# Deeper input buffering and relocated image stores in the norm stage, plus full chunk unrolling and a new PE issue order in the scan stage

A Trainium2 kernel in raw Bass, reviewed for correctness before it was run.

## The reference

~~~python
import numpy as np
import jax
import jax.numpy as jnp
def _softmax(x, axis=-1):
    return jax.nn.softmax(x, axis=axis)
def _gelu(x):
    return jax.nn.gelu(x, approximate=True)
def _silu(x):
    return jax.nn.silu(x)
def _sigmoid(x):
    return jax.nn.sigmoid(x)
def _layernorm(x, axis=-1, eps=1e-05):
    m = jnp.mean(x, axis=axis, keepdims=True)
    v = jnp.var(x, axis=axis, keepdims=True)
    return (x - m) / jnp.sqrt(v + eps)
def _scatter_add(tgt, idx, src, axis=0):
    return tgt.at[idx].add(src)
def _segment_sum(src, seg, n):
    return jax.ops.segment_sum(src, seg, n)
kernel_name = 'mk_seq_preln_d1_jaxref_r4_48d2ce'
def setup_inputs(seed: int=0):
    np.random.seed(seed)
    _w = jnp.asarray
    def _L0_attn_setup():
        import jax, jax.numpy as jnp
        import numpy as np
        B, L, D_MODEL = (4, 512, 256)
        D_INNER = 2 * D_MODEL
        D_STATE = 64
        D_CONV = 4
        DT_RANK = D_MODEL // 16
        def _mamba_block(x, ln_w, ln_b, W_in, conv_w, conv_b, W_xproj, W_dt, b_dt, A_log, D, W_out):
            residual = x
            mu = jnp.mean(x, axis=-1, keepdims=True)
            var = jnp.mean(jnp.square(x - mu), axis=-1, keepdims=True)
            xn = (x - mu) * jax.lax.rsqrt(var + 1e-05) * ln_w + ln_b
            xz = xn @ W_in
            xi, z = jnp.split(xz, 2, axis=-1)
            xc = jnp.transpose(xi, (0, 2, 1))
            xc = jax.lax.conv_general_dilated(xc, conv_w, window_strides=(1,), padding=[(D_CONV - 1, 0)], feature_group_count=D_INNER, dimension_numbers=('NCH', 'OIH', 'NCH'))
            xc = jnp.transpose(xc, (0, 2, 1)) + conv_b
            u = jax.nn.silu(xc)
            x_dbl = u @ W_xproj
            dt_r = x_dbl[..., :DT_RANK]
            Bm = x_dbl[..., DT_RANK:DT_RANK + D_STATE]
            Cm = x_dbl[..., DT_RANK + D_STATE:]
            delta = jax.nn.softplus(dt_r @ W_dt + b_dt)
            A = -jnp.exp(A_log)
            def step(h, inputs):
                d_t, B_t, C_t, u_t = inputs
                dA = jnp.exp(d_t[:, :, None] * A)
                h = h * dA + (d_t * u_t)[:, :, None] * B_t[:, None, :]
                y_t = jnp.einsum('bdn,bn->bd', h, C_t)
                return (h, y_t)
            h0 = jnp.zeros((x.shape[0], D_INNER, D_STATE), x.dtype)
            seq = (jnp.transpose(delta, (1, 0, 2)), jnp.transpose(Bm, (1, 0, 2)), jnp.transpose(Cm, (1, 0, 2)), jnp.transpose(u, (1, 0, 2)))
            _, ys = jax.lax.scan(step, h0, seq)
            y = jnp.transpose(ys, (1, 0, 2)) + u * D
            y = y * jax.nn.silu(z)
            out = y @ W_out
            return residual + out
        key = jax.random.key(seed)
        ks = jax.random.split(key, 10)
        inp = {}
        inp['x'] = jax.random.normal(ks[0], (B, L, D_MODEL), dtype=jnp.float32)
        inp['ln_w'] = jnp.ones((D_MODEL,), jnp.float32)
        inp['ln_b'] = jnp.zeros((D_MODEL,), jnp.float32)
        inp['W_in'] = jax.random.normal(ks[1], (D_MODEL, 2 * D_INNER), jnp.float32) / np.sqrt(D_MODEL)
        inp['conv_w'] = jax.random.normal(ks[2], (D_INNER, 1, D_CONV), jnp.float32) / np.sqrt(D_CONV)
        inp['conv_b'] = jax.random.normal(ks[3], (D_INNER,), jnp.float32) * 0.01
        inp['W_xproj'] = jax.random.normal(ks[4], (D_INNER, DT_RANK + 2 * D_STATE), jnp.float32) / np.sqrt(D_INNER)
        inp['W_dt'] = jax.random.normal(ks[5], (DT_RANK, D_INNER), jnp.float32) / np.sqrt(DT_RANK)
        inp['b_dt'] = jax.random.normal(ks[6], (D_INNER,), jnp.float32) * 0.1 - 4.0
        inp['A_log'] = jnp.log(jnp.broadcast_to(jnp.arange(1, D_STATE + 1, dtype=jnp.float32), (D_INNER, D_STATE)))
        inp['D'] = jnp.ones((D_INNER,), jnp.float32)
        inp['W_out'] = jax.random.normal(ks[7], (D_INNER, D_MODEL), jnp.float32) / np.sqrt(D_INNER)
        return inp
    _L0_attn_in = _L0_attn_setup()
    def _L0_ffn_setup():
        import jax, jax.numpy as jnp
        import numpy as np
        DIM = 256
        HIDDEN = 768
        SCALE = 1.0 / 127.0
        def _dequant(w_int, dtype):
            return w_int.astype(dtype) * jnp.asarray(SCALE, dtype)
        key = jax.random.key(seed)
        k_x, k_g, k_u, k_d = jax.random.split(key, 4)
        x = jax.random.normal(k_x, (4, 512, DIM), dtype=jnp.float32)
        w_gate = jax.random.randint(k_g, (HIDDEN, DIM), -127, 128, dtype=jnp.int32)
        w_up = jax.random.randint(k_u, (HIDDEN, DIM), -127, 128, dtype=jnp.int32)
        w_down = jax.random.randint(k_d, (DIM, HIDDEN), -127, 128, dtype=jnp.int32)
        return {'x': x, 'w_gate': w_gate, 'w_up': w_up, 'w_down': w_down}
    _L0_ffn_in = _L0_ffn_setup()
    _d = {'L0_attn_x': _L0_attn_in['x'], 'L0_attn_ln_w': _L0_attn_in['ln_w'], 'L0_attn_ln_b': _L0_attn_in['ln_b'], 'L0_attn_W_in': _L0_attn_in['W_in'], 'L0_attn_conv_w': _L0_attn_in['conv_w'], 'L0_attn_conv_b': _L0_attn_in['conv_b'], 'L0_attn_W_xproj': _L0_attn_in['W_xproj'], 'L0_attn_W_dt': _L0_attn_in['W_dt'], 'L0_attn_b_dt': _L0_attn_in['b_dt'], 'L0_attn_A_log': _L0_attn_in['A_log'], 'L0_attn_D': _L0_attn_in['D'], 'L0_attn_W_out': _L0_attn_in['W_out'], 'L0_ffn_w_gate': _L0_ffn_in['w_gate'], 'L0_ffn_w_up': _L0_ffn_in['w_up'], 'L0_ffn_w_down': _L0_ffn_in['w_down']}
    _x0 = _d['L0_attn_x']
    _d['L0_attn_x'] = jax.random.normal(jax.random.fold_in(jax.random.key(seed), 1), (4, 2048, 256), dtype=_x0.dtype)
    del _x0
    return _d
def reference(L0_attn_x, L0_attn_ln_w, L0_attn_ln_b, L0_attn_W_in, L0_attn_conv_w, L0_attn_conv_b, L0_attn_W_xproj, L0_attn_W_dt, L0_attn_b_dt, L0_attn_A_log, L0_attn_D, L0_attn_W_out, L0_ffn_w_gate, L0_ffn_w_up, L0_ffn_w_down):
    def _L0_attn_ref(x, ln_w, ln_b, W_in, conv_w, conv_b, W_xproj, W_dt, b_dt, A_log, D, W_out):
        import jax, jax.numpy as jnp
        import numpy as np
        B, L, D_MODEL = (4, 512, 256)
        D_INNER = 2 * D_MODEL
        D_STATE = 64
        D_CONV = 4
        DT_RANK = D_MODEL // 16
        def _mamba_block(x, ln_w, ln_b, W_in, conv_w, conv_b, W_xproj, W_dt, b_dt, A_log, D, W_out):
            residual = x
            mu = jnp.mean(x, axis=-1, keepdims=True)
            var = jnp.mean(jnp.square(x - mu), axis=-1, keepdims=True)
            xn = (x - mu) * jax.lax.rsqrt(var + 1e-05) * ln_w + ln_b
            xz = xn @ W_in
            xi, z = jnp.split(xz, 2, axis=-1)
            xc = jnp.transpose(xi, (0, 2, 1))
            xc = jax.lax.conv_general_dilated(xc, conv_w, window_strides=(1,), padding=[(D_CONV - 1, 0)], feature_group_count=D_INNER, dimension_numbers=('NCH', 'OIH', 'NCH'))
            xc = jnp.transpose(xc, (0, 2, 1)) + conv_b
            u = jax.nn.silu(xc)
            x_dbl = u @ W_xproj
            dt_r = x_dbl[..., :DT_RANK]
            Bm = x_dbl[..., DT_RANK:DT_RANK + D_STATE]
            Cm = x_dbl[..., DT_RANK + D_STATE:]
            delta = jax.nn.softplus(dt_r @ W_dt + b_dt)
            A = -jnp.exp(A_log)
            def step(h, inputs):
                d_t, B_t, C_t, u_t = inputs
                dA = jnp.exp(d_t[:, :, None] * A)
                h = h * dA + (d_t * u_t)[:, :, None] * B_t[:, None, :]
                y_t = jnp.einsum('bdn,bn->bd', h, C_t)
                return (h, y_t)
            h0 = jnp.zeros((x.shape[0], D_INNER, D_STATE), x.dtype)
            seq = (jnp.transpose(delta, (1, 0, 2)), jnp.transpose(Bm, (1, 0, 2)), jnp.transpose(Cm, (1, 0, 2)), jnp.transpose(u, (1, 0, 2)))
            _, ys = jax.lax.scan(step, h0, seq)
            y = jnp.transpose(ys, (1, 0, 2)) + u * D
            y = y * jax.nn.silu(z)
            out = y @ W_out
            return residual + out
        return _mamba_block(x, ln_w, ln_b, W_in, conv_w, conv_b, W_xproj, W_dt, b_dt, A_log, D, W_out)
    def _L0_ffn_ref(x, w_gate, w_up, w_down):
        import jax, jax.numpy as jnp
        import numpy as np
        DIM = 256
        HIDDEN = 768
        SCALE = 1.0 / 127.0
        def _dequant(w_int, dtype):
            return w_int.astype(dtype) * jnp.asarray(SCALE, dtype)
        wg = _dequant(w_gate, x.dtype)
        wu = _dequant(w_up, x.dtype)
        wd = _dequant(w_down, x.dtype)
        gate = jnp.einsum('bsd,hd->bsh', x, wg)
        up = jnp.einsum('bsd,hd->bsh', x, wu)
        h = jax.nn.silu(gate) * up
        return jnp.einsum('bsh,dh->bsd', h, wd)
    x = L0_attn_x
    x = x + _L0_attn_ref(_layernorm(x, axis=-1), L0_attn_ln_w, L0_attn_ln_b, L0_attn_W_in, L0_attn_conv_w, L0_attn_conv_b, L0_attn_W_xproj, L0_attn_W_dt, L0_attn_b_dt, L0_attn_A_log, L0_attn_D, L0_attn_W_out)
    x = x + _L0_ffn_ref(_layernorm(x, axis=-1), L0_ffn_w_gate, L0_ffn_w_up, L0_ffn_w_down)
    return x
_drawn_inputs = setup_inputs
def setup_inputs(seed=0):
    import zlib
    import numpy as np
    out = dict(_drawn_inputs(seed))
    spreads = {'L0_attn_ln_w': (1.0, 0.2), 'L0_attn_ln_b': (0.0, 0.1), 'L0_attn_D': (1.0, 0.2)}
    factors = {'L0_attn_conv_b': 21.421,
     'L0_attn_b_dt': 200.0,
     'L0_attn_W_xproj': 8.0,
     'L0_attn_W_dt': 8.0,
     'L0_attn_A_log': 8.0}
    for name, (base, spread) in spreads.items():
        noise = np.random.default_rng([zlib.crc32(name.encode()), seed]).standard_normal(out[name].shape)
        drawn = base * np.exp(spread * noise) if base else spread * noise
        out[name] = jnp.asarray(drawn.astype(out[name].dtype))
    for name, factor in factors.items():
        out[name] = (out[name] * factor).astype(out[name].dtype)
    return out
~~~

## The kernel before

This version passed the check below.

Parts that the change does not touch are left out, as marked.

~~~python
from contextlib import ExitStack
import concourse.bass as bass
from concourse import mybir
ALU = mybir.AluOpType
ACT = mybir.ActivationFunctionType
F32 = mybir.dt.float32
BF16 = mybir.dt.bfloat16
I32 = mybir.dt.int32
P = 128
BATCH, SEQ, DM = 4, 2048, 256
DI, NS, RANK, TAPS = 512, 64, 16, 4
HID = 768
TOK = BATCH * SEQ
EPS = 1e-5
WSCALE = 1.0 / 127.0
TW = 512
NT = TOK // TW
TPB = SEQ // TW
SUB = TW // P
KD = DM // P
MI = DI // P
MH = HID // P
N_TURNS = 3 * KD * MH
CH = 256
NB = TOK // CH
CPB = SEQ // CH
NG = DI // P
PAIRS = P // 2
QUADS = PAIRS // 4
SEG = CH + 1
COMBOS = [(i, j) for j in range(3) for i in range(3) if i + j < 4]
WSTEPS = 8
WIN = 2 * WSTEPS
SETS = CH // 16
DIRECT = [4, 6, 7, 10, 11, 14, 17, 20, 22, 26, 29, 31]
COPIED = [n for n in range(2 * QUADS) if n not in DIRECT]
U_BANKS = 3
COPIES = 4
RING = 4
LAG = 2
FIRST_C = 3
WINDOW_QUAD = 2
UNROLL = 4
Y_QUAD = 1
def turned_from(n):
    w, r = n // (KD * MH), n % (KD * MH)
    if w < 2:
        k, m = r // MH, r % MH
        return w, m * DM + k * P
    m, k = r // KD, r % KD
    return w, k * HID + m * P
def norm_stage(nc, d, xnT):
    with ExitStack() as ctx:
        def sb(name, shape, dt=F32):
            return ctx.enter_context(nc.sbuf_tensor(name, shape, dt))
        def sem(name):
            return ctx.enter_context(nc.semaphore(name))
        x = sb("n_x", [P, 2, SUB, DM])
        xa = sb("n_xa", [P, 2, SUB, DM])
        xn = sb("n_xn", [P, 2, SUB, DM])
        res = sb("n_res", [P, 2, SUB, DM])
        stats = sb("n_stats", [P, 2, 2, SUB, 6])
        mv = sb("n_mv", [P, 2, 2, SUB, 2])
        veps = sb("n_veps", [P, 2, 2, SUB])
        rstd = sb("n_rstd", [P, 2, 2, SUB])
        half = sb("n_half", [P, SUB])
        spare = sb("n_spare", [P, 1])
        ident = sb("n_ident", [P, P])
        lnw = sb("n_lnw", [P, KD])
        lnb = sb("n_lnb", [P, KD])
        a = sb("n_a", [P, MI, NS])
        a_split = sb("n_a_split", [P, 3, MI, NS], BF16)
        zeros = sb("n_zeros", [P, PAIRS * P // 2])
        raw = sb("n_raw", [P, 3, MH * DM], I32)
        w_bf = sb("n_w_bf", [P, 3, MH * DM], BF16)
        w_t = sb("n_w_t", [P, N_TURNS * P], BF16)
        ident_bf = sb("n_ident_bf", [P, P], BF16)
        turn_bank = ctx.enter_context(nc.psum_tensor("n_turn", [P, 2, 8 * P], BF16))
        tr = ctx.enter_context(nc.psum_tensor("n_tr", [P, 2, KD, TW], F32))
        x_loaded = [sem("x_loaded0"), sem("x_loaded1")]
        par_loaded = sem("par_loaded")
        consts = sem("consts")
        stats_done = sem("stats_done")
        mv_done = sem("mv_done")
        veps_done = sem("veps_done")
        rstd_done = sem("rstd_done")
        xa_done = sem("xa_done")
        xn_done = sem("xn_done")
        res_done = sem("res_done")
        res_stored = [sem("res_stored0"), sem("res_stored1")]
        tr_done = sem("tr_done")
        tr_read = sem("tr_read")
        a_loaded, a_exp, a_step = sem("a_loaded"), sem("a_exp"), sem("a_step")
        zeroed, image_zero = sem("zeroed"), sem("image_zero")
        parts_stored, placed = sem("parts_stored"), sem("placed")
        raw_loaded, w_cast, w_turned, w_read = sem("raw_loaded"), sem("w_cast"), sem("w_turned"), sem("w_read")
        w_t_stored = sem("w_t_stored")
        block = ctx.enter_context(nc.Block())
        xv = d["x"].rearrange("(i s p) c -> i p s c", s=SUB, p=P)
        rv = d["res"].rearrange("(i s p) c -> i p s c", s=SUB, p=P)
        @block.sync
        def _(sp):
            sp.dma_start(a[:, :, :], d["A_log"].rearrange("(m p) n -> p m n", p=P)).then_inc(a_loaded, 16)
            sp.dma_start(lnw[:, :], d["ln_w"].rearrange("(k p) -> p k", p=P), allow_slow_non_contiguous=True).then_inc(par_loaded, 16)
            sp.dma_start(lnb[:, :], d["ln_b"].rearrange("(k p) -> p k", p=P), allow_slow_non_contiguous=True).then_inc(par_loaded, 16)
            for w, name in enumerate(("w_gate", "w_up")):
                sp.dma_start(raw[:, w].rearrange("p (m c) -> p m c", c=DM),
                             d[name].rearrange("(m p) c -> p m c", p=P)).then_inc(raw_loaded, 16)
            sp.dma_start(raw[:, 2].rearrange("p (k h) -> p k h", h=HID),
                         d["w_down"].rearrange("(k p) h -> p k h", p=P)).then_inc(raw_loaded, 16)
            with sp.Fori(0, NT // 2) as j:
                for s in range(2):
                    sp.wait_ge(res_done, j * 2 + s + 1)
                    sp.dma_start(x[:, s], xv[j * 2 + s]).then_inc(x_loaded[s], 16)
        @block.vector
        def _(dve):
            def layernorm(j, s, k, src, dst, done):
                i = j * 2 + s
                for g in range(SUB):
                    nc.vector.bn_stats(stats[:, s, k, g, :], src[:, s, g, :]).then_inc(stats_done, 1)
                n = j * 16 + k * 8 + s * 4
                dve.wait_ge(stats_done, n + 4)
                nc.vector.memset(spare[:, 0:1], 0.0)
                for g in range(SUB):
                    nc.vector.bn_aggr(mv[:, s, k, g, :], stats[:, s, k, g, :]).then_inc(mv_done, 1)
                dve.wait_ge(mv_done, n + 4)
                nc.vector.tensor_scalar(veps[:, s, k, :], mv[:, s, k, :, 1], EPS, None, ALU.add).then_inc(veps_done, 1)
            def scaled(j, s, k, src, dst, done):
                dve.wait_ge(rstd_done, j * 4 + k * 2 + s + 1)
                for g in range(SUB):
                    nc.vector.tensor_scalar(dst[:, s, g, :], src[:, s, g, :], mv[:, s, k, g, 0:1],
                                            rstd[:, s, k, g:g + 1], ALU.subtract, ALU.mult).then_inc(done, 1)
            count = [0]
            def a_steps(ins):
                count[0] += 1
                ins.then_inc(a_step, 1)
                dve.wait_ge(a_step, count[0])
            dve.wait_ge(a_exp, 1)
            a_steps(nc.vector.tensor_scalar(a[:, :, :], a[:, :, :], -1.0, -3.0e38, ALU.mult, ALU.max))
            a_steps(nc.vector.tensor_copy(a_split[:, 0], a[:, :, :]))
            a_steps(nc.vector.tensor_tensor(a[:, :, :], a[:, :, :], a_split[:, 0], ALU.subtract))
            a_steps(nc.vector.tensor_copy(a_split[:, 1], a[:, :, :]))
            a_steps(nc.vector.tensor_tensor(a_split[:, 2], a[:, :, :], a_split[:, 1], ALU.subtract))
            dve.wait_ge(consts, 3)
            nc.vector.tensor_copy(ident_bf[:, :], ident[:, :]).then_inc(w_cast, 1)
            dve.wait_ge(raw_loaded, 48)
            nc.vector.tensor_copy(w_bf[:, :, :], raw[:, :, :]).then_inc(w_cast, 1)
            with dve.Fori(0, NT // 2) as j:
                for s in range(2):
                    dve.wait_ge(x_loaded[s], j * 16 + 16)
                    layernorm(j, s, 0, x, xa, xa_done)
                for s in range(2):
                    dve.wait_ge(res_done, j * 2 + s + 1)
                    scaled(j, s, 0, x, xa, xa_done)
                for s in range(2):
                    dve.wait_ge(xa_done, j * 8 + s * 4 + 4)
                    layernorm(j, s, 1, xa, xn, xn_done)
                for s in range(2):
                    dve.wait_ge(tr_done, j * 2 + s + 1)
                    scaled(j, s, 1, xa, xn, xn_done)
        @block.gpsimd
        def _(pool):
            nc.gpsimd.memset(half[:, :], -0.5).then_inc(consts, 1)
            nc.gpsimd.memset(ident[:, :], 0.0).then_inc(consts, 1)
            pool.wait_ge(consts, 2)
            nc.gpsimd.affine_select(out=ident[:, :], in_=ident[:, :], compare_op=ALU.not_equal, fill=1.0, base=0,
                                    pattern=[[-1, P]], channel_multiplier=1).then_inc(consts, 1)
            nc.gpsimd.memset(zeros[:, :], 0.0).then_inc(zeroed, 1)
            pool.sem_inc(res_done, 2)
            with pool.Fori(0, NT // 2) as j:
                for k in range(2):
                    for s in range(2):
                        pool.wait_ge(veps_done, j * 4 + k * 2 + s + 1)
                        nc.gpsimd.tensor_tensor(rstd[:, s, k, :], veps[:, s, k, :], half[:, :],
                                                ALU.pow).then_inc(rstd_done, 1)
                for s in range(2):
                    pool.wait_ge(xn_done, j * 8 + s * 4 + 4)
                    pool.wait_ge(res_stored[s], j * 16 + 16)
                    nc.gpsimd.tensor_tensor(res[:, s], x[:, s], xa[:, s], ALU.add).then_inc(res_done, 1)
        @block.tensor
        def _(pe):
            pe.wait_ge(w_cast, 2)
            for n in range(N_TURNS):
                if n % 4 == 0 and n >= 8:
                    pe.wait_ge(w_read, n // 4 - 1)
                w, at = turned_from(n)
                last = nc.tensor.transpose(turn_bank[:, n // 4 % 2, n % 4 * P:(n % 4 + 1) * P], w_bf[:, w, at:at + P],
                                           ident_bf[:, :])
                if n % 4 == 3:
                    last.then_inc(w_turned, 1)
            pe.wait_ge(consts, 3)
            pe.sem_inc(tr_done, 2)
            with pe.Fori(0, NT // 2) as j:
                for s in range(2):
                    pe.wait_ge(xn_done, j * 8 + s * 4 + 4)
                    pe.wait_ge(tr_read, j * 4 + s * 2 + 2)
                    for k in range(KD):
                        for g in range(SUB):
                            last = nc.tensor.transpose(tr[:, s, k, g * P:(g + 1) * P],
                                                       xn[:, s, g, k * P:(k + 1) * P], ident[:, :])
                    last.then_inc(tr_done, 1)
        @block.scalar
        def _(act):
# ... lines 204 to 208 left out
            act.wait_ge(zeroed, 1)
            for g in range(NG):
                act.dma_start(d["a_image"][g], zeros[:, :].bitcast(BF16)).then_inc(image_zero, 16)
            act.wait_ge(a_step, 5)
            for k in range(3):
                act.dma_start(d["a_parts"][k].rearrange("(m p) n -> p m n", p=P),
                              a_split[:, k]).then_inc(parts_stored, 16)
            for q in range(N_TURNS // 4):
                act.wait_ge(w_turned, q + 1)
                nc.scalar.activation(w_t[:, q * 4 * P:(q + 1) * 4 * P], turn_bank[:, q % 2, 0:4 * P], ACT.Identity
                                     ).then_inc(w_read, 1)
            act.wait_ge(w_read, N_TURNS // 4)
            act.dma_start(d["w_turned"], w_t[:, :]).then_inc(w_t_stored, 16)
            act.wait_ge(parts_stored, 48)
            act.wait_ge(image_zero, 16 * NG)
            row = PAIRS * P
            image = d["a_image"].tensor
            for g in range(NG):
                for c, (i, _) in enumerate(COMBOS):
                    for h in range(2):
                        dst = bass.AP(image, (g * P + c * 16 + 8 * h) * row + NS * h,
                                      [[row + 8 * P, 8], [P, 8], [1, NS]])
                        src = d["a_parts"][i, g * P + 64 * h:g * P + 64 * h + 64, :].rearrange("(k s) n -> k s n", k=8)
                        act.dma_start(dst, src).then_inc(placed, 16)
            act.wait_ge(par_loaded, 32)
            with act.Fori(0, NT // 2) as j:
                for s in range(2):
                    act.wait_ge(tr_done, j * 2 + s + 3)
                    for k in range(KD):
                        nc.scalar.activation(xnT[:, k, bass.ds((j * 2 + s) * TW, TW)], tr[:, s, k, :], ACT.Identity,
                                             bias=lnb[:, k:k + 1], scale=lnw[:, k:k + 1]).then_inc(tr_read, 1)
                    act.wait_ge(res_done, j * 2 + s + 3)
                    act.dma_start(rv[j * 2 + s], res[:, s]).then_inc(res_stored[s], 16)
            for s in range(2):
                act.wait_ge(res_stored[s], 16 * (NT // 2 + 1))
            act.wait_ge(w_t_stored, 16)
            act.wait_ge(placed, 16 * NG * len(COMBOS) * 2)
def project_stage(nc, d, xnT):
    with ExitStack() as ctx:
        def sb(name, shape, dt=F32):
            return ctx.enter_context(nc.sbuf_tensor(name, shape, dt))
        def sem(name):
            return ctx.enter_context(nc.semaphore(name))
        w_in = sb("p_w_in", [P, KD, 2 * DI])
        w_x = sb("p_w_x", [P, MI, RANK + 4 * NS])
        w_dt = sb("p_w_dt", [RANK, DI])
        conv_w = sb("p_conv_w", [P, MI, TAPS])
        conv_b = sb("p_conv_b", [P, MI])
        b_dt = sb("p_b_dt", [P, MI])
# ... lines 258 to 271 left out
        in_bank = ctx.enter_context(nc.psum_tensor("p_in", [P, 4, TW], F32))
        bk_bank = ctx.enter_context(nc.psum_tensor("p_bk", [P, 4, TW], F32))
# ... lines 274 to 300 left out
        block = ctx.enter_context(nc.Block())
        def over_tiles(eng, step):
            def batch(b, last):
                for c in range(TPB):
# ... lines 305 to 313 left out
        def _(sp):
# ... lines 315 to 317 left out
            for r in range(4):
                at, frm = RANK + NS * r, RANK + NS * (r // 2)
                sp.dma_start(w_x[:, :, at:at + NS], wx[:, :, frm:frm + NS]).then_inc(weights, 16)
            sp.dma_start(w_dt[:, :], d["W_dt"]).then_inc(weights, 16)
            sp.dma_start(conv_w[:, :, :], d["conv_w"].rearrange("(m p) o k -> p m (o k)", p=P)).then_inc(weights, 16)
# ... lines 323 to 331 left out
            def back_stores(i, c, b):
                sp.wait_ge(back_read, i * 7 + 10)
                sp.dma_start(d["B"][:, bass.ds(i * TW, TW)], bc[:, c % 2, 0, :]).then_inc(bc_stored[c % 2], 16)
                sp.wait_ge(d3_done, i + 2)
                sp.dma_start(d["C"][:, bass.ds(i * TW, TW)], bc[:, c % 2, 1, :]).then_inc(bc_stored[c % 2], 16)
                for k in range(3):
                    sp.dma_start(tile_of(d["dparts"][k], i), dparts[:, k]).then_inc(dparts_stored, 16)
# ... lines 339 to 347 left out
            for s in range(2):
                sp.wait_ge(u_stored[s], 16 * (NT // 2 + 1))
                sp.wait_ge(sz_stored[s], 16 * (NT // 2 + 1))
                sp.wait_ge(bc_stored[s], 32 * (NT // 2 + 1))
            sp.wait_ge(dparts_stored, 48 * (NT + 1))
            sp.wait_ge(uparts_stored, 48 * (NT + 1))
        @block.tensor
        def _(pe):
# ... lines 356 to 436 left out
        def _(dve):
# ... lines 438 to 440 left out
            def front(i, c, b):
                dve.wait_ge(xi_free, i + 1)
                for k in range(TAPS):
                    for m in range(MI):
# ... lines 445 to 449 left out
                        else:
                            dve.wait_ge(conv_step, i * 12 + (k - 1) * 4 + m + 1)
                            nc.vector.scalar_tensor_tensor(
                                out=acc[:, m, :], in0=tap, scalar=wk, in1=acc[:, m, :], op0=ALU.mult,
                                op1=ALU.add).then_inc(conv_step if k < TAPS - 1 else conv_done, 1)
                dve.wait_ge(conv_done, i * 4 + 4)
                if c + 1 < TPB:
# ... lines 457 to 459 left out
            def softplus(i):
                dve.wait_ge(exp_done, i + 1)
                dve.wait_ge(d3_done, i + 1)
                nc.vector.tensor_scalar(w1[:, :, :], ex[:, :, :], 1.0, None, ALU.add).then_inc(w1_done, 1)
                dve.wait_ge(w1_done, i + 1)
                nc.vector.scalar_tensor_tensor(out=ex[:, :, :], in0=w1[:, :, :], scalar=1.0, in1=ex[:, :, :],
# ... lines 466 to 470 left out
                nc.vector.scalar_tensor_tensor(out=lw[:, :, :], in0=v[:, :, :], scalar=0.0, in1=lw[:, :, :],
                                               op0=ALU.max, op1=ALU.add).then_inc(delta_done, 1)
            def split(i):
                for src, rest, parts, stored, first, whole, one, left, two in (
# ... lines 475 to 477 left out
                    dve.wait_ge(stored, i * 48 + 48)
                    nc.vector.tensor_copy(parts[:, 0], src[:, :, :]).then_inc(one, 1)
                    dve.wait_ge(one, i + 1)
                    if rest is du_rest:
                        dve.wait_ge(u3_done, i + 1)
                    nc.vector.tensor_tensor(rest[:, :, :], src[:, :, :], parts[:, 0], ALU.subtract).then_inc(left, 1)
                    dve.wait_ge(left, i + 1)
                    nc.vector.tensor_copy(parts[:, 1], rest[:, :, :]).then_inc(two, 1)
# ... lines 486 to 493 left out
        @block.gpsimd
        def _(pool):
            pool.sem_inc(u3_done, 1)
            pool.sem_inc(d3_done, 1)
            pool.sem_inc(du_done, 2)
            def step(i, c, b, ahead1, ahead2):
                pool.wait_ge(delta_done, i + 2)
                nc.gpsimd.tensor_tensor(du[:, :, :], lw[:, :, :], u[:, c % 2], ALU.mult).then_inc(du_done, 1)
                pool.wait_ge(d2_done, i + 1)
                nc.gpsimd.tensor_tensor(dparts[:, 2], w1[:, :, :], dparts[:, 1], ALU.subtract).then_inc(d3_done, 1)
                pool.wait_ge(u2_done, i + 1)
                nc.gpsimd.tensor_tensor(uparts[:, 2], du_rest[:, :, :], uparts[:, 1], ALU.subtract).then_inc(u3_done, 1)
            over_tiles(pool, step)
def scan_stage(nc, d):
    with ExitStack() as ctx:
        def sb(name, shape, dt=F32):
            return ctx.enter_context(nc.sbuf_tensor(name, shape, dt))
        def sem(name):
            return ctx.enter_context(nc.semaphore(name))
        NC, ND = len(COPIED), len(DIRECT)
# ... lines 514 to 516 left out
        NL = len(COMBOS) + 3 + 2
        H = [sb(f"s_h{s}", [P, PAIRS, SEG]) for s in range(2)]
# ... lines 519 to 524 left out
        window = sb("s_window", [P, CH * WIN])
        a_w = sb("s_a", [P, PAIRS, P], BF16)
        sel = sb("s_sel", [96, 16, P], BF16)
        yout = sb("s_y", [P, 2, 512])
        a_bank = ctx.enter_context(nc.psum_tensor("s_abank", [P, 2, 4, CH], F32))
        u_bank = ctx.enter_context(nc.psum_tensor("s_ubank", [P, U_BANKS, 2, CH], F32))
        y_bank = ctx.enter_context(nc.psum_tensor("s_ybank", [P, 512], F32))
# ... lines 532 to 543 left out
        y_ready = sem("y_ready")
        y_read = sem("y_read")
        y_stored = [sem("y_stored0"), sem("y_stored1")]
        block = ctx.enter_context(nc.Block())
        set_quads = [FIRST_C + s * (QUADS - FIRST_C) // SETS for s in range(SETS)]
        def over_chunks(eng, chunk, at_group=None, at_batch=None):
            with eng.Fori(0, NG) as g:
                if at_group:
                    at_group(g)
                with eng.Fori(0, BATCH) as b:
                    if at_batch:
                        at_batch(g, b)
                    with eng.Fori(0, CPB // UNROLL) as c:
                        for s in range(UNROLL):
                            chunk(g, b, (b * (CPB // UNROLL) + c) * UNROLL + s, s % 2)
        def number(g, i):
            return g * NB + i
        @block.sync
        def _(sp):
            def at_group(g):
                sp.wait_ge(u_ready, g * (NB * 2 * QUADS) + 4 * QUADS)
                sp.dma_start(a_w[:, :, :], d["a_image"][g]).then_inc(a_loaded, 16)
            def store(f, s):
                sp.wait_ge(y_read, f + 2)
                for ct in range(4):
                    dst = d["y"][f].rearrange("(e c r) k -> c r e k", c=4, r=WIN)[ct]
                    src = yout[32 * ct:32 * ct + WIN, s].rearrange("p (e k) -> p e k", k=64)
                    sp.dma_start(dst, src).then_inc(y_stored[s], 16)
            def chunk(g, b, i, s):
                f = number(g, i)
                sp.wait_ge(window_ready, f * 2 + 2)
                t = bass.ds(i * CH, CH)
                for c, (_, j) in enumerate(COMBOS):
                    src = d["dparts"][j, bass.ds(g * P, P), t].rearrange("(r s) t -> r s t", s=8)
                    sp.dma_start(dl[16 * c:16 * c + 16, s], src).then_inc(loaded[s], 16)
                for j in range(3):
                    src = d["uparts"][j, bass.ds(g * P, P), t].rearrange("(r s) t -> r s t", s=4)
                    sp.dma_start(duo_in[32 * j:32 * j + 32, s], src).then_inc(loaded[s], 16)
                sp.dma_start(Bs[:, s], d["B"][:, t]).then_inc(loaded[s], 16)
                sp.dma_start(Cs[:, s], d["C"][:, t]).then_inc(loaded[s], 16)
                store(f, s)
            over_chunks(sp, chunk, at_group)
            last = NG * NB
            store(last, 0)
            store(last + 1, 1)
            for s in range(2):
                sp.wait_ge(y_stored[s], 64 * (last // 2 + 2))
        @block.tensor
        def _(pe):
            pe.sem_inc(u_ready, 4 * QUADS)
            pe.wait_ge(sel_ready, 4)
            pe.wait_ge(y_read, 1)
            pe.sem_inc(y_ready, 1)
            def contract(f, e, s):
                if e == 0:
                    pe.wait_ge(scan_done, f * QUADS + QUADS)
# ... lines 600 to 602 left out
                for tt in range(4 * (e % 2), 4 * (e % 2) + 4):
                    for ct in range(4):
                        t = (e // 2) * (4 * WSTEPS) + ct * WSTEPS + tt
                        last = nc.tensor.matmul(y_bank[32 * ct:32 * ct + WIN, col:col + 64],
                                                window[:, t * WIN:(t + 1) * WIN], H[s][:, :, 1 + t],
                                                start=(tt == 0), stop=(tt == WSTEPS - 1))
                if e == SETS - 1:
                    last.then_inc(y_ready, 1)
            def chunk(g, b, i, s):
                f = number(g, i)
                pe.wait_ge(a_loaded, g * 16 + 16)
                pe.wait_ge(loaded[s], (f - s) * (8 * NL) + 16 * NL)
                for q in range(QUADS):
                    pe.wait_ge(exp_done, f * QUADS + q + 1)
                    for k in range(4):
                        last = nc.tensor.matmul(a_bank[:, q % 2, k, :], a_w[:, 4 * q + k, :],
                                                dl[:, s, (4 * q + k) % 8, :], start=True, stop=True)
                    last.then_inc(a_ready, 1)
                    for n in (2 * q, 2 * q + 1):
                        users = [m for m in range(2 * QUADS) if m % U_BANKS == n % U_BANKS]
                        before, back = (n - U_BANKS, 0) if n >= U_BANKS else (users[-1], 1)
                        if before in COPIED:
                            pe.wait_ge(u_copied, (f + (1 - back)) * NC + copied_before[before + 1])
                        else:
                            pe.wait_ge(dbu_dve, (f + (1 - back)) * ND + direct_before[before + 1])
                        k = n % 2
                        nc.tensor.matmul(u_bank[:, n % U_BANKS], sel[:, q, :], duo_in[:, s, 2 * k:2 * k + 2, :],
                                         start=True, stop=True).then_inc(u_ready, 1)
                    for e in range(SETS):
                        if set_quads[e] == q:
                            contract(f, e, 1 - s)
            over_chunks(pe, chunk)
            for e in range(SETS):
                contract(NG * NB, e, 1)
        @block.scalar
        def _(act):
            act.sem_inc(exp_done, 2)
            act.sem_inc(u_copied, NC)
            for s in range(2):
                act.sem_inc(y_stored[s], 64)
            def take_y(f, s):
                act.wait_ge(y_stored[s], (f - s) * 32 + 64)
                act.wait_ge(y_ready, f + 1)
                nc.scalar.activation(yout[:, s], y_bank[:, :], ACT.Identity).then_inc(y_read, 1)
            def chunk(g, b, i, s):
                f = number(g, i)
                for q in range(QUADS):
# ... lines 650 to 652 left out
                    for n in (2 * q, 2 * q + 1):
                        if n not in COPIED:
                            continue
                        c = copied_before[n]
                        act.wait_ge(dbu_pool, f * NC + (NC + c - COPIES + 1))
# ... lines 658 to 660 left out
                    if q == Y_QUAD:
                        take_y(f, s)
            over_chunks(act, chunk)
            take_y(NG * NB, 0)
            take_y(NG * NB + 1, 1)
        @block.vector
        def _(dve):
# ... lines 668 to 673 left out
            def at_batch(g, b):
                n = g * (NB + BATCH) + b * (CPB + 1)
                dve.wait_ge(carry_done, n + 1)
                nc.vector.memset(H[0][:, :, 0:1], 0.0).then_inc(carry_done, 1)
            def lay_window(f, s):
                dve.wait_ge(y_ready, f + 1)
                dve.wait_ge(window_ready, f * 2 + 2)
                for p in range(2):
# ... lines 682 to 684 left out
                    src = Cs[64 * p:64 * p + 64, s, :].rearrange("p (a c) -> p a c", c=WSTEPS)
                    nc.vector.tensor_copy(dst, src).then_inc(window_ready, 1)
            def chunk(g, b, i, s):
                f = number(g, i)
                dve.wait_ge(loaded[s], (f - s) * (8 * NL) + 16 * NL)
                for q in range(QUADS + LAG):
# ... lines 691 to 709 left out
                    nc.vector.tensor_tensor_scan(h, decay[:, r % RING].rearrange("p a t -> p (a t)"), h, 0.0,
                                                 ALU.mult, ALU.add).then_inc(scan_done, 1)
                dve.wait_ge(scan_done, f * QUADS + 2 * QUADS)
                nc.vector.tensor_copy(H[1 - s][:, :, 0:1], H[s][:, :, CH:SEG]).then_inc(carry_done, 1)
            over_chunks(dve, chunk, at_batch=at_batch)
            lay_window(NG * NB, 1)
        @block.gpsimd
        def _(pool):
            pool.sem_inc(dbu_pool, NC)
            nc.gpsimd.memset(sel[:, :, :], 0.0).then_inc(sel_ready, 1)
            pool.wait_ge(sel_ready, 1)
            v = sel[:, :, :].rearrange("p q (h n) -> p q h n", h=2)
            for j in range(3):
                pool.wait_ge(sel_ready, j + 1)
                nc.gpsimd.affine_select(out=v, in_=v, compare_op=ALU.not_equal, fill=1.0, base=-32 * j,
                                        pattern=[[-1, 16], [-16, 2], [0, NS]],
                                        channel_multiplier=1).then_inc(sel_ready, 1)
            def chunk(g, b, i, s):
                f = number(g, i)
                pool.wait_ge(loaded[s], (f - s) * (8 * NL) + 16 * NL)
                pool.wait_ge(y_ready, f + 1)
                for c, n in enumerate(COPIED):
                    pool.wait_ge(u_copied, f * NC + (NC + c + 1))
                    nc.gpsimd.tensor_tensor(H[s][:, 2 * n:2 * n + 2, 1:SEG], ducopy[:, c % COPIES],
                                            Bs[:, s:s + 1, :].broadcast_to([P, 2, CH]),
                                            ALU.mult).then_inc(dbu_pool, 1)
            over_chunks(pool, chunk)
def output_stage(nc, d):
    with ExitStack() as ctx:
        def sb(name, shape, dt=F32):
            return ctx.enter_context(nc.sbuf_tensor(name, shape, dt))
        def sem(name):
            return ctx.enter_context(nc.semaphore(name))
# ... lines 743 to 766 left out
        tr = ctx.enter_context(nc.psum_tensor("o_tr", [P, 2, TW], F32))
        gu = ctx.enter_context(nc.psum_tensor("o_gu", [P, 2, 2, TW], F32))
        ob = ctx.enter_context(nc.psum_tensor("o_ob", [P, SUB, DM], F32))
# ... lines 770 to 792 left out
        block = ctx.enter_context(nc.Block())
        def over_tiles(eng, first, second):
            for k in range(3):
                first(0, 0, k)
# ... lines 797 to 809 left out
        def _(sp):
# ... lines 811 to 818 left out
            def first(i, s, k):
# ... lines 820 to 822 left out
                for m in range(NG):
                    src = yv[bass.ds(i * 2 + (2 + m * NB), 2)].rearrange("f (s p) c -> p (f s) c", p=P)
                    sp.dma_start(y[:, :, m, :], src).then_inc(y_loaded, 16)
                sp.wait_ge(gated, i * 4 + 4)
                sp.dma_start(u[:, :, :], tile_of(d["u"], i)).then_inc(u_loaded, 16)
# ... lines 828 to 843 left out
            second(NT - 1, None, 2)
            sp.wait_ge(out_stored, 16 * (NT + 1))
        @block.tensor
        def _(pe):
# ... lines 848 to 882 left out
            def second(i, s, k, last_tile=False):
# ... lines 884 to 895 left out
                else:
                    pe.wait_ge(hid_done, i * 6 + 12)
                    pe.wait_ge(x1_done, NT + 1 if last_tile else i + 3)
                    for g in range(SUB):
                        for m in range(MH):
# ... lines 901 to 927 left out
        def _(dve):
# ... lines 929 to 936 left out
            def first(i, s, k):
                if k == 0:
# ... lines 939 to 941 left out
                    for m in range(MI):
                        dve.wait_ge(tr_ready, i * 6 + 5 + m)
                        nc.vector.scalar_tensor_tensor(out=yg[:, m, :], in0=u[:, m, :], scalar=dskip[:, m:m + 1],
                                                       in1=tr[:, m % 2, :], op0=ALU.mult,
                                                       op1=ALU.add).then_inc(y_taken, 1)
                    for m in range(MI):
                        dve.wait_ge(y_taken, i * 4 + 5 + m)
                        nc.vector.tensor_tensor(yg[:, m, :], yg[:, m, :], sz[:, m, :], ALU.mult).then_inc(gated, 1)
                if k == 1:
                    dve.wait_ge(res_loaded, i * 16 + 16)
                    dve.wait_ge(proj_ready, i + 2)
                    nc.vector.tensor_tensor(x1[:, s], ob[:, :, :], res[:, :, :], ALU.add).then_inc(x1_done, 1)
                    dve.wait_ge(x1_done, i + 2)
                    for g in range(SUB):
                        nc.vector.bn_stats(stats[:, g, :], x1[:, s, g, :]).then_inc(stats_done, 1)
                    dve.wait_ge(stats_done, i * 4 + 4)
                    nc.vector.memset(spare[:, 0:1], 0.0)
                    for g in range(SUB):
                        nc.vector.bn_aggr(mv[:, g, :], stats[:, g, :]).then_inc(mv_done, 1)
                    dve.wait_ge(mv_done, i * 4 + 4)
                    nc.vector.tensor_scalar(veps[:, :], mv[:, :, 1], EPS, None, ALU.add).then_inc(veps_done, 1)
                    dve.wait_ge(rstd_done, i + 1)
                    dve.wait_ge(tr_ready, i * 6 + 4)
# ... lines 965 to 972 left out
            def second(i, s, k, last_tile=False):
# ... lines 974 to 981 left out
                else:
                    dve.wait_ge(down_ready, i + 2)
                    dve.wait_ge(out_stored, i * 16 + 16)
                    nc.vector.scalar_tensor_tensor(out=out[:, :, :], in0=ob[:, :, :], scalar=WSCALE, in1=x1[:, s],
                                                   op0=ALU.mult, op1=ALU.add).then_inc(out_done, 1)
            over_tiles(dve, first, second)
        @block.gpsimd
        def _(pool):
            nc.gpsimd.memset(half[:, :], -0.5).then_inc(consts, 1)
            nc.gpsimd.memset(ident[:, :], 0.0).then_inc(consts, 1)
            pool.wait_ge(consts, 2)
            nc.gpsimd.affine_select(out=ident[:, :], in_=ident[:, :], compare_op=ALU.not_equal, fill=1.0, base=0,
                                    pattern=[[-1, P]], channel_multiplier=1).then_inc(consts, 1)
            with pool.Fori(0, NT) as i:
                pool.wait_ge(veps_done, i + 1)
                nc.gpsimd.tensor_tensor(rstd[:, :], veps[:, :], half[:, :], ALU.pow).then_inc(rstd_done, 1)
                for kk in range(KD):
                    pool.wait_ge(xpart2, i * 2 + 1 + kk)
                    nc.gpsimd.tensor_tensor(xparts[:, 2, kk, :], xrest[:, kk, :], xparts[:, 1, kk, :],
                                            ALU.subtract).then_inc(xpart3, 1)
def build(nc, d):
    d = dict(d)
    def scratch(name, shape, dt=F32):
        d[name] = nc.dram_tensor(f"scratch_{name}", shape, dt, kind="Internal").ap()
# ... lines 1006 to 1016 left out
    with nc.sbuf_tensor("xnT", [P, KD, TOK], F32) as xnT:
# ... lines 1018 to 1021 left out
_INS = ["x", "ln_w", "ln_b", "W_in", "conv_w", "conv_b", "W_xproj", "W_dt", "b_dt", "A_log", "D", "W_out"]
_FFN = ["w_gate", "w_up", "w_down"]
def kernel(**inputs):
# ... lines 1025 to 1029 left out
    for name, key in [(n, f"L0_attn_{n}") for n in _INS] + [(n, f"L0_ffn_{n}") for n in _FFN]:
        a = np.ascontiguousarray(inputs[key])
        arrays[f"in_{name}"] = a
        d[name] = nc.dram_tensor(f"in_{name}", a.shape, mybir.dt.from_np(a.dtype), kind="ExternalInput").ap()
    d["x"] = d["x"].rearrange("b t c -> (b t) c")
    out = nc.dram_tensor("out", (BATCH, SEQ, DM), F32, kind="ExternalOutput").ap()
# ... lines 1036 to 1039 left out
~~~

## The change

The norm stage gets four slots for `x` and `xa`, so that input loads and first-layernorm statistics can run up to four tiles ahead of the residual sum. The 64 small stores that build `a_image` move from the ACT queue to SP and are spread between the later tile loads, which lets ACT enter its tile loop sooner. In the scan stage the eight chunks of a batch are fully unrolled, which removes one loop level. PE now issues its share of the previous chunk's output contraction ahead of the quad's `u_bank` matmuls.

~~~diff
--- before.py
+++ after.py
@@ -39,9 +39,8 @@
 RING = 4
 LAG = 2
 FIRST_C = 3
 WINDOW_QUAD = 2
-UNROLL = 4
 Y_QUAD = 1
 def turned_from(n):
     w, r = n // (KD * MH), n % (KD * MH)
     if w < 2:
@@ -54,10 +53,10 @@
         def sb(name, shape, dt=F32):
             return ctx.enter_context(nc.sbuf_tensor(name, shape, dt))
         def sem(name):
             return ctx.enter_context(nc.semaphore(name))
-        x = sb("n_x", [P, 2, SUB, DM])
-        xa = sb("n_xa", [P, 2, SUB, DM])
+        x = sb("n_x", [P, 4, SUB, DM])
+        xa = sb("n_xa", [P, 4, SUB, DM])
         xn = sb("n_xn", [P, 2, SUB, DM])
         res = sb("n_res", [P, 2, SUB, DM])
         stats = sb("n_stats", [P, 2, 2, SUB, 6])
         mv = sb("n_mv", [P, 2, 2, SUB, 2])
@@ -76,9 +75,9 @@
         w_t = sb("n_w_t", [P, N_TURNS * P], BF16)
         ident_bf = sb("n_ident_bf", [P, P], BF16)
         turn_bank = ctx.enter_context(nc.psum_tensor("n_turn", [P, 2, 8 * P], BF16))
         tr = ctx.enter_context(nc.psum_tensor("n_tr", [P, 2, KD, TW], F32))
-        x_loaded = [sem("x_loaded0"), sem("x_loaded1")]
+        x_loaded = [sem(f"x_loaded{q}") for q in range(4)]
         par_loaded = sem("par_loaded")
         consts = sem("consts")
         stats_done = sem("stats_done")
         mv_done = sem("mv_done")
@@ -95,8 +94,12 @@
         parts_stored, placed = sem("parts_stored"), sem("placed")
         raw_loaded, w_cast, w_turned, w_read = sem("raw_loaded"), sem("w_cast"), sem("w_turned"), sem("w_read")
         w_t_stored = sem("w_t_stored")
         block = ctx.enter_context(nc.Block())
+        def over_pairs(eng, pair):
+            with eng.Fori(0, NT // 4) as jj:
+                for r in range(2):
+                    pair(jj * 2 + r, r)
         xv = d["x"].rearrange("(i s p) c -> i p s c", s=SUB, p=P)
         rv = d["res"].rearrange("(i s p) c -> i p s c", s=SUB, p=P)
         @block.sync
         def _(sp):
@@ -107,18 +110,31 @@
                 sp.dma_start(raw[:, w].rearrange("p (m c) -> p m c", c=DM),
                              d[name].rearrange("(m p) c -> p m c", p=P)).then_inc(raw_loaded, 16)
             sp.dma_start(raw[:, 2].rearrange("p (k h) -> p k h", h=HID),
                          d["w_down"].rearrange("(k p) h -> p k h", p=P)).then_inc(raw_loaded, 16)
-            with sp.Fori(0, NT // 2) as j:
-                for s in range(2):
-                    sp.wait_ge(res_done, j * 2 + s + 1)
-                    sp.dma_start(x[:, s], xv[j * 2 + s]).then_inc(x_loaded[s], 16)
+            row = PAIRS * P
+            image = d["a_image"].tensor
+            places = [(g, c, h) for g in range(NG) for c in range(len(COMBOS)) for h in range(2)]
+            for i in range(NT):
+                if i >= 4:
+                    sp.wait_ge(res_done, i + 1)
+                sp.dma_start(x[:, i % 4], xv[i]).then_inc(x_loaded[i % 4], 16)
+                if i == 3:
+                    sp.wait_ge(parts_stored, 48)
+                    sp.wait_ge(image_zero, 16 * NG)
+                if i < 3:
+                    continue
+                here = places[(i - 3) * len(places) // (NT - 3):(i - 2) * len(places) // (NT - 3)]
+                for g, c, h in here:
+                    dst = bass.AP(image, (g * P + c * 16 + 8 * h) * row + NS * h, [[row + 8 * P, 8], [P, 8], [1, NS]])
+                    src = d["a_parts"][COMBOS[c][0], g * P + 64 * h:g * P + 64 * h + 64, :]
+                    sp.dma_start(dst, src.rearrange("(k s) n -> k s n", k=8)).then_inc(placed, 16)
+            sp.wait_ge(placed, 16 * len(places))
         @block.vector
         def _(dve):
-            def layernorm(j, s, k, src, dst, done):
-                i = j * 2 + s
+            def layernorm(j, s, k, src):
                 for g in range(SUB):
-                    nc.vector.bn_stats(stats[:, s, k, g, :], src[:, s, g, :]).then_inc(stats_done, 1)
+                    nc.vector.bn_stats(stats[:, s, k, g, :], src[:, g, :]).then_inc(stats_done, 1)
                 n = j * 16 + k * 8 + s * 4
                 dve.wait_ge(stats_done, n + 4)
                 nc.vector.memset(spare[:, 0:1], 0.0)
                 for g in range(SUB):
@@ -127,9 +143,9 @@
                 nc.vector.tensor_scalar(veps[:, s, k, :], mv[:, s, k, :, 1], EPS, None, ALU.add).then_inc(veps_done, 1)
             def scaled(j, s, k, src, dst, done):
                 dve.wait_ge(rstd_done, j * 4 + k * 2 + s + 1)
                 for g in range(SUB):
-                    nc.vector.tensor_scalar(dst[:, s, g, :], src[:, s, g, :], mv[:, s, k, g, 0:1],
+                    nc.vector.tensor_scalar(dst[:, g, :], src[:, g, :], mv[:, s, k, g, 0:1],
                                             rstd[:, s, k, g:g + 1], ALU.subtract, ALU.mult).then_inc(done, 1)
             count = [0]
             def a_steps(ins):
                 count[0] += 1
@@ -144,40 +160,43 @@
             dve.wait_ge(consts, 3)
             nc.vector.tensor_copy(ident_bf[:, :], ident[:, :]).then_inc(w_cast, 1)
             dve.wait_ge(raw_loaded, 48)
             nc.vector.tensor_copy(w_bf[:, :, :], raw[:, :, :]).then_inc(w_cast, 1)
-            with dve.Fori(0, NT // 2) as j:
+            def pair(j, r):
                 for s in range(2):
-                    dve.wait_ge(x_loaded[s], j * 16 + 16)
-                    layernorm(j, s, 0, x, xa, xa_done)
+                    dve.wait_ge(x_loaded[2 * r + s], (j - r) * 8 + 16)
+                    layernorm(j, s, 0, x[:, 2 * r + s])
                 for s in range(2):
                     dve.wait_ge(res_done, j * 2 + s + 1)
-                    scaled(j, s, 0, x, xa, xa_done)
+                    scaled(j, s, 0, x[:, 2 * r + s], xa[:, 2 * r + s], xa_done)
                 for s in range(2):
                     dve.wait_ge(xa_done, j * 8 + s * 4 + 4)
-                    layernorm(j, s, 1, xa, xn, xn_done)
+                    layernorm(j, s, 1, xa[:, 2 * r + s])
                 for s in range(2):
                     dve.wait_ge(tr_done, j * 2 + s + 1)
-                    scaled(j, s, 1, xa, xn, xn_done)
+                    scaled(j, s, 1, xa[:, 2 * r + s], xn[:, s], xn_done)
+            over_pairs(dve, pair)
         @block.gpsimd
         def _(pool):
             nc.gpsimd.memset(half[:, :], -0.5).then_inc(consts, 1)
             nc.gpsimd.memset(ident[:, :], 0.0).then_inc(consts, 1)
             pool.wait_ge(consts, 2)
             nc.gpsimd.affine_select(out=ident[:, :], in_=ident[:, :], compare_op=ALU.not_equal, fill=1.0, base=0,
                                     pattern=[[-1, P]], channel_multiplier=1).then_inc(consts, 1)
             nc.gpsimd.memset(zeros[:, :], 0.0).then_inc(zeroed, 1)
-            pool.sem_inc(res_done, 2)
-            with pool.Fori(0, NT // 2) as j:
+            pool.sem_inc(res_done, 4)
+            def pair(j, r):
                 for k in range(2):
                     for s in range(2):
                         pool.wait_ge(veps_done, j * 4 + k * 2 + s + 1)
                         nc.gpsimd.tensor_tensor(rstd[:, s, k, :], veps[:, s, k, :], half[:, :],
                                                 ALU.pow).then_inc(rstd_done, 1)
                 for s in range(2):
                     pool.wait_ge(xn_done, j * 8 + s * 4 + 4)
                     pool.wait_ge(res_stored[s], j * 16 + 16)
-                    nc.gpsimd.tensor_tensor(res[:, s], x[:, s], xa[:, s], ALU.add).then_inc(res_done, 1)
+                    nc.gpsimd.tensor_tensor(res[:, s], x[:, 2 * r + s], xa[:, 2 * r + s],
+                                            ALU.add).then_inc(res_done, 1)
+            over_pairs(pool, pair)
         @block.tensor
         def _(pe):
             pe.wait_ge(w_cast, 2)
             for n in range(N_TURNS):
@@ -218,32 +237,20 @@
                 nc.scalar.activation(w_t[:, q * 4 * P:(q + 1) * 4 * P], turn_bank[:, q % 2, 0:4 * P], ACT.Identity
                                      ).then_inc(w_read, 1)
             act.wait_ge(w_read, N_TURNS // 4)
             act.dma_start(d["w_turned"], w_t[:, :]).then_inc(w_t_stored, 16)
-            act.wait_ge(parts_stored, 48)
-            act.wait_ge(image_zero, 16 * NG)
-            row = PAIRS * P
-            image = d["a_image"].tensor
-            for g in range(NG):
-                for c, (i, _) in enumerate(COMBOS):
-                    for h in range(2):
-                        dst = bass.AP(image, (g * P + c * 16 + 8 * h) * row + NS * h,
-                                      [[row + 8 * P, 8], [P, 8], [1, NS]])
-                        src = d["a_parts"][i, g * P + 64 * h:g * P + 64 * h + 64, :].rearrange("(k s) n -> k s n", k=8)
-                        act.dma_start(dst, src).then_inc(placed, 16)
             act.wait_ge(par_loaded, 32)
             with act.Fori(0, NT // 2) as j:
                 for s in range(2):
                     act.wait_ge(tr_done, j * 2 + s + 3)
                     for k in range(KD):
                         nc.scalar.activation(xnT[:, k, bass.ds((j * 2 + s) * TW, TW)], tr[:, s, k, :], ACT.Identity,
                                              bias=lnb[:, k:k + 1], scale=lnw[:, k:k + 1]).then_inc(tr_read, 1)
-                    act.wait_ge(res_done, j * 2 + s + 3)
+                    act.wait_ge(res_done, j * 2 + s + 5)
                     act.dma_start(rv[j * 2 + s], res[:, s]).then_inc(res_stored[s], 16)
             for s in range(2):
                 act.wait_ge(res_stored[s], 16 * (NT // 2 + 1))
             act.wait_ge(w_t_stored, 16)
-            act.wait_ge(placed, 16 * NG * len(COMBOS) * 2)
 def project_stage(nc, d, xnT):
     with ExitStack() as ctx:
         def sb(name, shape, dt=F32):
             return ctx.enter_context(nc.sbuf_tensor(name, shape, dt))
@@ -552,11 +559,10 @@
                     at_group(g)
                 with eng.Fori(0, BATCH) as b:
                     if at_batch:
                         at_batch(g, b)
-                    with eng.Fori(0, CPB // UNROLL) as c:
-                        for s in range(UNROLL):
-                            chunk(g, b, (b * (CPB // UNROLL) + c) * UNROLL + s, s % 2)
+                    for c in range(CPB):
+                        chunk(g, b, b * CPB + c, c % 2)
         def number(g, i):
             return g * NB + i
         @block.sync
         def _(sp):
@@ -617,8 +623,11 @@
                     for k in range(4):
                         last = nc.tensor.matmul(a_bank[:, q % 2, k, :], a_w[:, 4 * q + k, :],
                                                 dl[:, s, (4 * q + k) % 8, :], start=True, stop=True)
                     last.then_inc(a_ready, 1)
+                    for e in range(SETS):
+                        if set_quads[e] == q:
+                            contract(f, e, 1 - s)
                     for n in (2 * q, 2 * q + 1):
                         users = [m for m in range(2 * QUADS) if m % U_BANKS == n % U_BANKS]
                         before, back = (n - U_BANKS, 0) if n >= U_BANKS else (users[-1], 1)
                         if before in COPIED:
@@ -627,11 +636,8 @@
                             pe.wait_ge(dbu_dve, (f + (1 - back)) * ND + direct_before[before + 1])
                         k = n % 2
                         nc.tensor.matmul(u_bank[:, n % U_BANKS], sel[:, q, :], duo_in[:, s, 2 * k:2 * k + 2, :],
                                          start=True, stop=True).then_inc(u_ready, 1)
-                    for e in range(SETS):
-                        if set_quads[e] == q:
-                            contract(f, e, 1 - s)
             over_chunks(pe, chunk)
             for e in range(SETS):
                 contract(NG * NB, e, 1)
         @block.scalar
~~~

## The check

The check is the build for the chip, then a run in the instruction-level simulator with its race detector on. The run must end, and the outputs must be finite and agree with the reference within bounds. The ways it can end:

A. it passes
B. a data race: two accesses to the same memory (SBUF, PSUM or DRAM) that nothing orders, a PSUM bank conflict among them
C. a semaphore race: a wait that different increments can meet, or an increment or clear that is not ordered with a wait and can change what the wait sees
D. deadlock or hang: instructions wait on each other for ever, whether the build finds the cycle, the simulator stops, or the run times out
E. NaN or inf turns up in an output or on the way
F. wrong values: finite, but they differ from the reference by more than the check allows
G. a read of memory that was never written or still holds another tile's data, or an access out of bounds
H. the build refuses the kernel: no space, an operand or instruction that the hardware rules do not allow, or a check of the builder such as low-precision accumulation
I. the chip stops the program with an error

## The review, before the run

Sizes: NT = 16, QUADS = 16, SETS = 16, CPB = 8, and `COMBOS` has 8 entries.

**Scan, PE reorder (least trusted place).** `contract(f, 15, 1 - s)` raises `y_ready` in quad 15. It used to follow matmuls n = 30 and 31, and now it precedes them. So `y_ready` no longer implies that those two reads of `duo_in[:, s]` are finished.
- SP reloads that slot for chunk F after `sp.wait_ge(window_ready, f * 2 + 2)`, which `lay_window(F-1)` meets. That runs on DVE after all of DVE's chunk F-2.
- 31 is in `DIRECT`, so DVE consumed n = 31 of chunk F-2 after its `u_ready`. It also waited for that chunk's last scan (`dve.wait_ge(scan_done, f * QUADS + 2 * QUADS)`).
- The chain is PE n = 31, DVE, `window_ready`, SP. It also covers n = 30 and every `dl` read, since PE runs in order. `Bs` reads by Pool are covered through the scans.
- `a_w` is reloaded on the full `u_ready` count, which is unchanged.
- `H` and `window` are released by `y_ready`, which still follows every contraction matmul.

**Scan, deadlock.** `set_quads` starts 3, 3, 4, 5, so contraction's waits now stand before n = 6 and 7 of quad 3.
- They need the scans of chunk f-1, whose u matmuls are all issued.
- They need the window laid by DVE at quad 2. With `LAG = 2` and `DIRECT` starting at 4, DVE to that point needs no u matmul and no scan of chunk f.
- They need `take_y` on ACT at quad 1.
- PE has issued everything these need by the end of quad 2. Some wait lines are not shown, but none plausibly needs n = 6 or 7.

**PSUM.** `a_bank` takes 4 banks, `u_bank` 3 and `y_bank` 1. The order within each bank is unchanged. The contraction groups keep their sequence, and interposed matmuls hit other banks, so no accumulation flag is disturbed.

**Unroll.** `b * CPB + c` with `c % 2` gives the old indices, and CPB is even, so parity carries across batches. The code is about twice as long, with one fewer loop register. No other use of `UNROLL` is visible.

**Norm, slot counts.** `res_done` starts at 4 and reaches i + 5 after tile i.
- SP waits for i + 1 before loading tile i, so tile i-4 has been summed. DVE's wait before writing `xa` has the same value.
- ACT's `j * 2 + s + 5` is tile i itself.
- `x_loaded[2 * r + s]` is waited at `(j - r) * 8 + 16` = 16(jj + 1), matching loads of slot i % 4. The next load on that semaphore follows the tile's sum, so increments cannot mix.

**Norm, buffers still two deep.**
- `xn` waits for `tr_done`, and `res` for `res_stored`.
- `veps` is rewritten only after DVE has waited for `rstd_done`.
- `rstd` is rewritten after Pool has waited for the pair's `xn_done`.
- `mv[:, s, 1]` loses the indirect fence through the old load. Reader and next writer are both DVE, with waits on later DVE completions between them (`stats_done`). The passing version's bare `memset(spare…)` relies on the same in-order rule.

**Image stores.** The slices `(i - 3) * 64 // 13` to `(i - 2) * 64 // 13` for i = 3..15 cover 0..64 exactly once. SP waits for `parts_stored` 48 and `image_zero` 64 first. Those depend only on DMAs SP has already issued, so no cycle forms. SP's final wait is 16 × 64 = 1024, so nothing is in flight at block end.

**Space.** `x` and `xa` grow by 8 KiB each. With `xnT` at 64 KiB, the visible norm allocations come to about 168 KiB per partition. The Trainium skill's "SBUF — State Buffer" page gives about 208 KiB usable.

**Shapes and numerics.** `x[:, 2 * r + s]` sliced again by `g` gives the same [P, 256] operands. No arithmetic or dtype changes, and each `x` or `xa` slot is written before it is read.

Chances: A 87, B 4, C 1, D 3, E 0.5, F 1.5, G 1, H 1.5, I 0.5.

Forecast: A

## The result

The version passed the check.

## Which parts matter

Each of these was run through the same check:

- the change without its part at lines 169 to 232 (from `pool.sem_inc(res_done, 2)`) of the kernel before: failed with a data race ("RaceCondition: Single-core race (core 0) / WRITE(scratch_a_image) without proper synchronization with prior op WRITE(scratch_a_image) that updates placed to 16, but this WRITE only waited on placed >= 0. Both are SDMA packets (numbered per (queue, engine) ring, over the whole run, in the order their producers registered them): prior is packets on HWDGE queue of SP (qSPDynamicHW) engines 0,1,2,3,4,5,6,7 (#10 on engine 0); current is packets on HWDGE queue of Activation (qActDynamicHW) engines 0,1,2,3,4,5,6,7 (#8 on engine 0): different DMA queues, and not")
- the change without its part at lines 240 to 245 (from `act.wait_ge(res_done, j * 2 + s + 3)`) of the kernel before: failed with a data race ("RaceCondition: Single-core race (core 0) / READ(n_res) without proper synchronization with prior op WRITE(n_res) which is Pool instruction #15, but this READ is only synchronized with Pool instructions through #13. The current op is SDMA packets on HWDGE queue of Activation (qActDynamicHW) engines 0,1,2,3,4,5,6,7,8,9,10,11,12,13,14,15 (#8 on engine 0). / Prior Instruction I-444 :  PL TensorTensor wait:S[res_stored0]>=R[Pool_tmp_441] out=[dt.float32@n_res_set:[[2048, 128], [1, 1024]]] in=[dt.float32@n_x_set:[[4096, 128], [1, 1024]], dt.float32@n_xa_set:[[")

## Why

**Residual count, ACT side (a run decides).** `pool.sem_inc(res_done, 4)` seeds the count, so it reads 5 + i once tile i is summed. ACT's `act.wait_ge(res_done, j * 2 + s + 5)` therefore names the tile it stores. The run without this edit kept `+ 3` against a seed of 4 (it also kept ACT's closing wait on `placed`, which the message as printed does not name). For the first tile of each slot the wait asks for 3 and 4, which the seed alone meets. The store could then read `res` before Pool wrote it. The detector said so: `READ(n_res) without proper synchronization with prior op WRITE(n_res)`. The seed and this wait, which names the tile just summed, had to move together; SP's and DVE's waits keep the value i + 1 and so reach two tiles further back.

**Residual count, producer side (not run alone).** SP's `sp.wait_ge(res_done, i + 1)` needs i - 3 sums, so tile i - 4 is finished and slot `i % 4` is free. Pool's sum waits for the tile's `xn_done`, which follows the earlier DVE reads of that `x` and `xa`. DVE's wait before writing `xa` has the same value. With the seed left at 2 and `+ 5` kept, Pool's sum of tile 2 would wait for ACT's store of tile 0 (`res_stored[0]` at 32, taking its seed as 16 from the final wait). In ACT's code that store stands behind `res_done` 5, which would need the sum of tile 2: a cycle by count, not run.

**Load semaphores.** Each of the four `x_loaded` semaphores serves one slot. The wait `(j - r) * 8 + 16` equals 16(jj + 1), one load per trip. The next load on that semaphore comes only after the tile's sum, so increments of two loads cannot mix.

**Image stores (a run decides that the move must be whole).** SP issues slices that cover the 64 places once, after `parts_stored` 48 and `image_zero`, and then waits for `placed` 1024. The run without lines 169 to 232 kept ACT's copy of these stores beside SP's. Both queues then wrote `scratch_a_image`, and the detector reported write against write: SP's queue for the earlier packets, Activation's for the later. That run also left the Pool edits out, but it stopped on the image race, so it shows nothing about them.

**Scan reorder (supported only by the pass).** `contract` now precedes n = 6, 7 in quad 3 and n = 30, 31 in quad 15. Two things had to hold.
- The contraction must not need those matmuls. It waits for scans of the previous chunk, and for a window laid around quad `WINDOW_QUAD`, which is 2.
- Nothing may use `y_ready` as proof that n = 30 and 31 are done. SP reloads `duo_in` behind `window_ready`. DVE raises that after a whole earlier chunk, which ended at `dve.wait_ge(scan_done, f * QUADS + 2 * QUADS)`. Entry 31 is in `DIRECT`, so DVE consumed it, and PE issues n = 30 before it.

Starting the contraction at quad 0 or 1, before the window is laid, could close a cycle between PE and ACT, whose `take_y` at quad 1 it needs; not run.

**Unroll.** `b * CPB + c` with `c % 2` gives the former indices and slots, since CPB is 8.

**Not settled.** No run leaves out a scan part, the SP schedule, or the four-slot `x` and `xa` alone. Some seeds and waits of the scan are not printed. Nothing shown measures speed.

## On a chip

The simulator pass leaves open how the many small image stores, now on SP's queue among the tile loads, behave in time on a chip; nothing shown measures it. That SP and ACT transfers run on the same 16 DMA engines, and that only the full semaphore count means the data has landed, rests on the Trainium skill's page "DMA: Bandwidth & Descriptors"; the code does wait for the full `placed` count before the block ends.

## The review in hindsight

The forecast was right. The deciding step for the norm stage was the slot count: "`res_done` starts at 4 and reaches i + 5 after tile i", followed by "ACT's `j * 2 + s + 5` is tile i itself". The run with the old `+ 3` confirms that this line carried the correctness of the store. The review also showed that the slices cover 0..64 exactly once. The other run shows that two queues issuing these stores would have been a race.

For the scan it noticed what the reorder gives up, that "`y_ready` no longer implies that those two reads of `duo_in[:, s]` are finished", and closed it through DVE, the scans and `window_ready`. The pass agrees with that chain, but no left-out run tests it.

It named the PE reorder as the least trusted place, while both failures shown come from the norm stage. Those failures come from half-made edits, so they do not make the ranking wrong. No real flaw in the argument appears.

## What to carry to other kernels

When buffer depth grows by raising a semaphore's seed, list every wait on that semaphore and recompute it: a wait that means one particular tile is finished must grow with the seed, or the seed alone can meet it, while a wait for a free slot may keep its value if it is meant to reach back by the new depth. When DMA stores move between SP's and ACT's queues, check that the old queue no longer issues them, since these two queues writing the same bytes are unordered unless a semaphore wait orders them, and check that their full completion count is still waited for. The Trainium skill's DMA page names the completion semaphore as the ordering a kernel author has between DMAs.
